# A change to a kernel

A Trainium2 kernel in raw Bass. Each change is traced through the code before it is run; then its result is given, and at the end why.

## The inputs

From the reference program:

~~~python
kernel_name = 'mk_lm_tower_d1_tok_ids1024_r4_229b86'
~~~

The reference program's inputs, by name, type and shape:

~~~text
x: int32 [64, 256]
L0_tok_freq_real_w: float32 [50257, 32]
L0_tok_freq_imag_w: float32 [50257, 32]
L0_tok_mode_weights: float32 [32]
L0_tok_phase_offset: float32 [32]
L0_tok_fte_w: float32 [64, 256]
L0_tok_fte_b: float32 [256]
L0_tok_pos_phases: float32 [1024, 256]
L0_tok_afno_wr: float32 [8, 32, 32, 32]
L0_tok_afno_wi: float32 [8, 32, 32, 32]
L0_tok_ln1_g: float32 [256]
L0_tok_ln1_b: float32 [256]
L0_tok_mlp_w1: float32 [256, 1024]
L0_tok_mlp_b1: float32 [1024]
L0_tok_mlp_w2: float32 [1024, 256]
L0_tok_mlp_b2: float32 [256]
L0_tok_ln2_g: float32 [256]
L0_tok_ln2_b: float32 [256]
L0_attn_Wq: float32 [256, 256]
L0_attn_bq: float32 [256]
L0_attn_Wk: float32 [256, 256]
L0_attn_bk: float32 [256]
L0_attn_Wv: float32 [256, 256]
L0_attn_bv: float32 [256]
L0_attn_q_conv: float32 [256, 4]
L0_attn_k_conv: float32 [256, 4]
L0_attn_v_conv: float32 [256, 4]
L0_attn_Wa: float32 [256, 16]
L0_attn_ba: float32 [16]
L0_attn_Wb: float32 [256, 16]
L0_attn_bb: float32 [16]
L0_attn_Wg: float32 [256, 256]
L0_attn_bg: float32 [256]
L0_attn_gn_scale: float32 [256]
L0_attn_gn_bias: float32 [256]
L0_attn_Wo: float32 [256, 256]
L0_attn_bo: float32 [256]
L0_ffn_ternary_weight: int32 [256, 256]
L0_ffn_bias: float32 [256]
L0_ffn_act_scale: float32 []
~~~

## The kernel

This version passes the check below. Parts that the changes do not touch are left out, as marked.

~~~python
import math
from contextlib import ExitStack
import concourse.bass as bass
import numpy as np
from concourse import mybir
FP32 = mybir.dt.float32
BF16 = mybir.dt.bfloat16
FP16 = mybir.dt.float16
INT32 = mybir.dt.int32
ALU = mybir.AluOpType
ACT = mybir.ActivationFunctionType
AX = mybir.AxisListType
P = 128
# ... lines 14 to 19 left out
def done(n):
    return n + 1 + HEAD_START
def stored_to(n):
    return 16 * (n + 1)
class Steps:
    def __init__(self, eng, sem):
        self.eng, self.sem, self.base, self.n = eng, sem, 0, 0
    def at(self, base):
# ... lines 28 to 32 left out
def turns(eng, stages, items, unroll=SLOTS, head=0, between=None, own={}):
    most = max(lag for _, lag in stages) + head
    def turn(k, start):
        for stage, lag in (own.get(k, stages) if isinstance(k, int) else stages):
            if not isinstance(k, int) or 0 <= k - lag < items:
# ... lines 38 to 49 left out
class Scope:
# ... lines 51 to 61 left out
    def sem(self, name):
        self.held.append(self.nc.alloc_semaphore(f"{self.tag}_{name}"))
        return self.held[-1]
    def sems(self, name, n=SLOTS):
        return [self.sem(f"{name}{i}") for i in range(n)]
# ... lines 67 to 82 left out
class Ahead:
    def __init__(self, s, sems, mixed_sb, dims):
        T, TB, DH, G = dims["T"], dims["TB"], dims["D"] // dims["NH"], dims["B"] * dims["NH"] // P
        whole = mixed_sb[:].rearrange("p h b r m -> p (h b r m)")
        n, m = G * DH * TB, G * T
        self.k = whole[:, 0:n].rearrange("p (g e t) -> p g e t", g=G, e=DH)
# ... lines 89 to 93 left out
        self.sems = sems
        self.k_loaded, self.ab_loaded = sems.sems("k_loaded", G - 1), sems.sem("ab_loaded")
ROW_SCALE, WEIGHT_MAX = 1024.0, 16384.0
class Constants:
    def __init__(self, kept, dims):
        B, D = dims["B"], dims["D"]
        H2, NT = D // P, 2 * dims["T"] // P
        at = 0
        def take(words, dt=FP32):
            nonlocal at
            at += words
            view = kept[:, at - words:at]
# ... lines 106 to 114 left out
def embed_and_transform(nc, d, dims, modes_sb, afno_sb, halves, spare):
    B, T, D, M = dims["B"], dims["T"], dims["D"], dims["M"]
    TH, H2, F = T // P, D // P, 2 * M
    FLY, IDS = 4, 4
    HK, NH = dims["H"] // P, dims["NH"]
# ... lines 120 to 124 left out
    with ExitStack() as ctx:
# ... lines 126 to 157 left out
        ids_loaded = s.sems("ids_loaded", IDS)
        gather_gate, turn_gate = s.sem("gather_gate"), s.sem("turn_gate")
        gathered = s.sems("gathered", FLY)
# ... lines 161 to 167 left out
        stored = s.sems("stored", FLY)
        matrices_loaded = s.sem("matrices_loaded")
        with nc.Block() as block:
            @block.sync
            def _(sp):
                for at in range(IDS - 1):
                    sp.dma_start(id_slot[:, at], d["ids"][:, at * FLY * TH:(at + 1) * FLY * TH]).then_inc(ids_loaded[at], 16)
# ... lines 175 to 210 left out
            def _(pool):
# ... lines 212 to 218 left out
                def gather(b, at, slot):
                    pool.wait_ge(rows_turned, done(b - FLY))
                    pool.sem_inc(gather_gate, 1)
                    for c in range(TH):
                        n = slot * TH + c
                        pool.indirect_dma_start(rows[:, slot, c], None, d["table"],
                                                bass.IndirectOffsetOnAxis(id_slot[:, at, n:n + 1], axis=0))\
                            .then_inc(gathered[slot], 16)
                with pool.Fori(0, B // FLY // IDS) as k:
                    for at in range(IDS):
                        pool.wait_ge(ids_loaded[at], k * 16 + 16)
                        for slot in range(FLY):
                            gather((k * IDS + at) * FLY + slot, at, slot)
            @block.vector
            def _(dve):
# ... lines 234 to 281 left out
                def prepare(k):
# ... lines 283 to 286 left out
                    elif k == 9:
                        take_max(0, ALU.max, halves.maxes, w1_scaled)
                    elif k == 12:
                        take_max(1, ALU.min, halves.mins, wp_whole)
                    elif k == 15:
# ... lines 292 to 294 left out
                    elif k == 18:
# ... lines 296 to 298 left out
                    elif k == 21:
# ... lines 300 to 307 left out
                    elif k == 27:
# ... lines 309 to 313 left out
                    elif k == 31:
# ... lines 315 to 320 left out
            def _(act):
# ... lines 322 to 331 left out
                def load_ids(b, at):
                    act.wait_ge(rows_turned, done(b - (IDS - 1) * FLY - 1))
                    act.dma_start(id_slot[:, at], d["ids"][:, bass.ds(b * TH, FLY * TH)]).then_inc(ids_loaded[at], 16)
# ... lines 335 to 346 left out
                def prepare(k):
# ... lines 348 to 353 left out
                    elif k == 24:
# ... lines 355 to 357 left out
                    elif k == 28:
                        nc.scalar.activation(halves.wp[:, 0], wp_whole, ACT.Copy, scale=scale_cols[:, 2, 1:2]).then_inc(w_high, 1)
                turns(act, [(copy_rows, 0), (copy_modes, 2)], B, FLY * IDS, head=30, between=prepare)
                for at in range(IDS):
                    act.wait_ge(ids_loaded[at], stored_to(B // FLY // IDS - (at == IDS - 1)))
            @block.tensor
            def _(pe):
# ... lines 365 to 393 left out
                def prepare(k):
# ... lines 395 to 403 left out
                    elif k == 17:
                        pe.wait_ge(max_taken, 1)
                        nc.tensor.transpose(p_max[0:2, 0:P], halves.maxes[:], ident[:]).then_inc(max_turned, 1)
                    elif k == 20:
# ... lines 408 to 410 left out
def mix_modes(nc, dims, modes_sb, afno_sb, mixed_sb):
    B, D, M = dims["B"], dims["D"], dims["M"]
    H2, G = D // P, MODES_AT_ONCE
    NG = M // G
    with ExitStack() as ctx:
# ... lines 416 to 421 left out
        with nc.Block() as block:
            @block.tensor
            def _(pe):
                for h in range(H2):
                    for i in range(NG // SLOTS):
                        for slot in range(SLOTS):
                            n = h * NG + i * SLOTS + slot
                            pe.wait_ge(shrunk, done(n - SLOTS))
                            for g in range(G):
                                out = p_mix[slot][:, g * 2 * B:(g + 1) * 2 * B]
                                for part in range(2):
                                    first = (i * SLOTS + slot) * (G * 3) + g * 3 + 1 - part
                                    parts = modes_sb[:, h, first:first + 2, :].rearrange("p c b -> p (c b)")
# ... lines 435 to 454 left out
def layers(nc, d, dims, mixed_sb, halves, ahead):
    B, T, D, M, H = dims["B"], dims["T"], dims["D"], dims["M"], dims["H"]
    NH, TB = dims["NH"], dims["TB"]
    H2, NP, HK = D // P, B // 2, H // P
    NT = 2 * T // P
# ... lines 460 to 464 left out
    DH, G = D // NH, B * NH // P
    HALVES = ((0, 0), (0, 1), (1, 0))
    USES = NQ + H2 + 1
    with ExitStack() as ctx:
# ... lines 469 to 507 left out
        res_loaded = s.sems("res_loaded")
# ... lines 509 to 520 left out
        h_stored = s.sems("h_stored")
        proj_done, pre_ready, conv_step, conv_done, silu_done = (s.sem("proj_done"), s.sem("pre_ready"),
                                                                 s.sem("conv_step"), s.sem("conv_done"), s.sem("silu_done"))
        gate_ready, ab_ready = s.sem("gate_ready"), s.sem("ab_ready")
        conv_stored, gate_stored, ab_stored = s.sems("conv_stored", NQ), s.sem("gate_stored"), s.sem("ab_stored")
# ... lines 526 to 528 left out
        with nc.Block() as block:
            @block.sync
            def _(sp):
# ... lines 532 to 554 left out
                def store_gates(i, slot):
                    sp.wait_ge(gate_ready, done(i * H2 + H2 - 1))
                    sp.dma_start(d["gate"][bass.ds(i, 1)].rearrange("a p c t -> p (a c) t"), gate[:]).then_inc(gate_stored, 16)
                    sp.wait_ge(ab_ready, done(i))
# ... lines 559 to 561 left out
                def store_qkv(i, slot):
                    for n in range(NQ):
                        kind, hf = n // H2, n % H2
                        sp.wait_ge(silu_done, done(i * NQ + n))
                        for bb in range(1 if isinstance(i, int) and i == NP - 1 else 2):
# ... lines 567 to 570 left out
                def load_keys(i, slot):
                    if isinstance(i, int) and i == NP - 1:
# ... lines 573 to 586 left out
            def _(pool):
# ... lines 588 to 605 left out
                def row(n):
                    return rows[:, n:n + 1, :].broadcast_to([P, NT, D])
# ... lines 608 to 638 left out
                for g in range(G - 1):
# ... lines 640 to 642 left out
                    for rows_left in (DH // 2, DH // 4, DH // 8):
# ... lines 644 to 648 left out
            def _(dve):
# ... lines 650 to 667 left out
                def row(n):
                    return rows[:, n:n + 1, :].broadcast_to([P, NT, D])
# ... lines 670 to 686 left out
                def low_half(sems, i, slot, x, halves):
                    high, turned, split = sems
# ... lines 689 to 758 left out
            def _(act):
                for sm in (x2_high, xn_high, gelu_done, pre_ready, silu_done, gate_ready, ab_ready, *normed):
# ... lines 761 to 785 left out
                def project_rest(i, slot):
# ... lines 787 to 790 left out
                    nc.scalar.activation(ab[:], p_proj[NQ][0:2 * NH, :], ACT.Identity, bias=bab[:],
                                         scale=scale_cols[0:2 * NH, 3, 1:2]).then_inc(ab_ready, 1)
# ... lines 793 to 799 left out
                def activate(i, slot):
                    for n in range(NQ):
                        act.wait_ge(conv_done, done(i * NQ + n))
                        nc.scalar.activation(conv_out[:, n], conv_out[:, n], ACT.Silu).then_inc(silu_done, 1)
                        if isinstance(i, int) and i == NP - 1:
# ... lines 805 to 829 left out
            def _(pe):
# ... lines 831 to 837 left out
                def inverse(i, slot):
                    pe.wait_ge(mix_t_ready, done(i))
                    pe.wait_ge(x2_ready, done(i - 1))
                    if not isinstance(i, int) or i >= 3:
# ... lines 842 to 876 left out
                def project(i, uses):
                    pe.wait_ge(xn_turned, stored_to(i + SLOTS))
                    for n in uses:
                        if n == 2:
                            pe.wait_ge(ab_ready, done(i - 1))
                        elif n == 3:
                            pe.wait_ge(gate_ready, done((i - 1) * H2))
                        elif 4 <= n < USES - 1:
                            pe.wait_ge(pre_ready, done(i * NQ + n - 4))
                        out = p_proj[n][:, :] if n != NQ else p_proj[n][0:2 * NH, :]
                        for c in range(H2):
                            if n == NQ:
                                at, width = 4 * H2 * D + c * 2 * NH, 2 * NH
                            else:
                                m = n if n < NQ else n - 1
                                at, width = (m // H2 * H2 + c) * D + (m % H2) * P, P
                            for m, (of_w, of_x) in enumerate(HALVES):
                                last = nc.tensor.matmul(out.rearrange("p (j t) -> p j t", t=P), wp[:, of_w, at:at + width], xnt[:, of_x, :, c],
# ... lines 895 to 904 left out
def delta_scan(nc, d, dims, ahead, kept, qs, o_done):
    B, T, NH, TB, D = dims["B"], dims["T"], dims["NH"], dims["TB"], dims["D"]
    DH = D // NH
    G, NTB = B * NH // P, T // TB
    GC = G // 2
# ... lines 910 to 912 left out
    EQ = DH // QUARTERS
    assert SEG == 4 and NTB % SLOTS == 0 and GC == 4
    with ExitStack() as ctx:
        s = Scope(nc, ctx, "scan")
        ident = s.sb("ident", [P, P])
        s.held, ahead.sems.held = s.held + ahead.sems.held, []
        q = s.sb("q", [P, SLOTS, G, DH, TB])
        keys = [ahead.k, s.sb("k", [P, G, DH, TB])[:]]
        v = s.sb("v", [P, SLOTS, G, DH, TB])
        o = s.sb("o", [P, SLOTS, G, DH, TB])
        alpha, k_scale = ahead.alpha, ahead.beta
        v_scale = kept[:].rearrange("p (g t) -> p g t", g=G)
        half = s.sb("half", [P, G])
        squares = s.sb("squares", [P, 2, DH, TB])
        small = s.sb("small", [P, 4, 2, TB])
        inv_q = s.sb("inv_q", [P, SLOTS, G, TB])
        k_factor = s.sb("k_factor", [P, TB])
        uk = [s.sb(f"uk{x}", [P, GC, DH, DH]) for x in range(2)]
        Sq = s.sb("Sq", [P, SLOTS, DH, 2, G, DH])
        r = [s.sb(f"r{x}", [P, GC, DH]) for x in range(2)]
        u = [s.sb(f"u{x}", [P, GC, DH]) for x in range(2)]
        unused = s.sb("unused", [P, 2, DH * TB])
        sums = s.sb("sums", [P, 2, G, NTB + 1])
        tot = s.sb("tot", [P, 6, G])
        scales = s.sb("scales", [P, 2, G])
        S = [s.ps(f"S{x}", [P, GC, DH, DH]) for x in range(2)]
        Sk = s.ps("Sk", [P, GC, DH, DH])
        p_o = [s.ps(f"p_o{i}", [P, 512]) for i in range(SLOTS)]
        H2, BG = D // P, B // G
        late = Constants(kept, dims)
        stage = k_scale.rearrange("p g t -> p (g t)")
        tern = stage[:, 0:H2 * D].bitcast(INT32)
        ternf = stage[:, H2 * D:2 * H2 * D]
        rest = stage[:, 2 * H2 * D:3 * H2 * D]
        rows = stage[:, 3 * H2 * D:3 * H2 * D + D]
        folds = squares[:].rearrange("p k e t -> p (k e t)")
        row_part = folds[:, 0:D // 2].bitcast(BF16)
        spread = folds[:, D:D + H2 * P + BG]
# ... lines 951 to 957 stand in the diff
        squared, summed, rooted, normed = s.sem("squared"), s.sem("summed"), s.sem("rooted"), s.sem("normed")
        folded, first_step = s.sem("folded"), s.sem("first_step")
        inverted, inv_kept, factored = s.sem("inverted"), s.sem("inv_kept"), s.sem("factored")
        k_scaled, v_scaled = s.sem("k_scaled"), s.sem("v_scaled")
        prod = [s.sem(f"prod{x}") for x in range(2)]
        red = [s.sem(f"red{x}") for x in range(2)]
        u_ready = [s.sem(f"u_ready{x}") for x in range(2)]
        uk_ready = [s.sem(f"uk_ready{x}") for x in range(2)]
        decayed = [s.sem(f"decayed{x}") for x in range(2)]
        state = [s.sem(f"state{x}") for x in range(2)]
        by_q_ready = [s.sem(f"by_q_ready{x}") for x in range(2)]
        o_summed, o_ready, o_totalled = s.sem("o_summed"), s.sem("o_ready"), s.sem("o_totalled")
        o_stored = s.sems("o_stored")
        LOWEST = -60.0
        ALPHA_MIN = 1.0 / (1.0 + math.exp(-LOWEST))
        s_gate = s.sem("s_gate")
        a_gate, v_gate, e_gate, p_gate = s.sem("a_gate"), s.sem("v_gate"), s.sem("e_gate"), s.sem("p_gate")
        var_ready, t_step, scales_ready = s.sem("var_ready"), s.sem("t_step"), s.sem("scales_ready")
        qs_loaded, late_loaded, late_step, ended_early, last_squared = (s.sem("qs_loaded"), s.sem("late_loaded"), s.sem("late_step"),
                                                                       s.sem("ended_early"), s.sem("last_squared"))
        batch_ready, spread_done, end_step = s.sem("batch_ready"), s.sem("spread_done"), s.sem("end_step")
        LATE, LAST = NTB - 1, TB - 2 * SEG
        early_q = Sq[:, 1].rearrange("p e t g d -> p (e t g d)")[:, 0:2 * G * TB].rearrange("p (n g t) -> p n g t", n=2, g=G)
        first_factor = ahead.sums
        def groups(x):
            return slice(x * GC, (x + 1) * GC)
        def tile_of(kind, slot):
            return (q[:, slot], keys[slot], v[:, slot])[kind]
        def over_d(kind, slot, gs, t):
            return tile_of(kind, slot)[:, gs, :, bass.ds(t, 1)].broadcast_to([P, gs.stop - gs.start, DH, DH])
        def last_step(tb, sg, st, slot):
            if isinstance(sg, int) and sg * SEG + st == 0:
                return tb * TB - 1, 1 - slot, TB - 1
            return tb * TB + sg * SEG + st - 1, slot, sg * SEG + st - 1
        def tiles(eng, segment, unrolled=False):
            def tile(tb, slot, before, after):
                segment(tb, 0, slot, before, after)
                with eng.Fori(1, G) as sg:
                    segment(tb, sg, slot, True, after)
# ... lines 997 to 1000 left out
            if unrolled:
                for sg in range(G):
                    segment(NTB - 1, sg, 1, True, False)
            else:
                tile(NTB - 1, 1, True, False)
        def steady(n):
            return small[:, n]
        with nc.Block() as block:
            @block.sync
            def _(sp):
# ... lines 1011 to 1013 left out
                sp.dma_start(keys[0][:, G - 1].rearrange("p e t -> p (e t)"), last).then_inc(k_loaded, 16)
# ... lines 1015 to 1017 left out
                def load_first(kind, g, landed):
                    src = d["qkv"][kind, 0, g * (B // G):(g + 1) * (B // G)].rearrange("b (h e) t -> (b h) (e t)", h=NH)
                    sp.dma_start(tile_of(kind, 0)[:, g].rearrange("p e t -> p (e t)"), src).then_inc(landed[g], 16)
                def load_group(tb, g, slot):
                    sp.wait_ge(squared, done(tb * G + g - 1))
                    for kind in range(3):
                        src = d["qkv"][kind, bass.ds(tb, 1), bass.ds(g * (B // G), B // G)].rearrange("a b (h e) t -> (b h) (a e t)", h=NH)
                        dst = tile_of(kind, slot)[:, bass.ds(g, 1)]
                        sp.dma_start(dst.rearrange("p a e t -> p (a e t)"), src).then_inc(group_loaded, 16)
                def store(tb, g, slot):
                    sp.wait_ge(o_ready, done(tb * PAIRS + PAIRS - 1))
                    sp.sem_inc(s_gate, 1)
                    dst = d["o"][bass.ds(g * (B // G), B // G), :, bass.ds(tb * TB, TB)].rearrange("b (h e) t -> (b h) e t", h=NH)
                    last = isinstance(tb, int) and tb == NTB - 1
                    sp.dma_start(dst, o[:, slot, bass.ds(g, 1)].rearrange("p a e t -> p (a e) t"))\
                        .then_inc(o_done[g] if last else o_stored[slot], 16)
                def tile(tb, slot, before):
                    if before:
                        for x in range(2):
                            sp.wait_ge(by_q_ready[x], done(tb * TB - 1))
                    load_group(tb + 1, 0, 1 - slot)
                    if before:
                        store(tb - 1, 0, 1 - slot)
                    with sp.Fori(1, G) as g:
# ... lines 1042 to 1053 stand in the diff
                        tile(k * SLOTS + 1 + w, (1 + w) % SLOTS, True)
                for g in range(G):
                    store(NTB - 2, g, 0)
                sp.wait_ge(v_scaled, done(NTB * G - 1))
                sp.wait_ge(k_scaled, done(NTB * G - 1))
                sp.dma_start(tern.rearrange("p (c n) -> p c n", c=H2), d["ternary"].rearrange("(c p) n -> p c n", p=P)).then_inc(late_loaded, 16)
                sp.dma_start(rows, d["ffn_bias"]).then_inc(late_loaded, 16)
                sp.dma_start(late.wo, d["wo"].rearrange("(c p) n -> p c n", p=P)).then_inc(late_loaded, 16)
                sp.dma_start(spread, d["spread"]).then_inc(late_loaded, 16)
                sp.dma_start(late.gn, d["gn"]).then_inc(late_loaded, 16)
                sp.dma_start(late.half, d["half"][:, 0:2 * T // P]).then_inc(late_loaded, 16)
                for g in range(G // 2):
                    store(NTB - 1, g, 1)
                sp.wait_ge(o_stored[0], G * stored_to(NTB // SLOTS))
                sp.wait_ge(o_stored[1], G * stored_to(NTB // SLOTS - 1))
            @block.gpsimd
            def _(pool):
                for sm in (normed, factored, v_scaled):
                    pool.sem_inc(sm, HEAD_START)
                pool.sem_inc(normed, G)
                pool.sem_inc(factored, G)
                pool.wait_ge(k_loaded, 16)
                nc.gpsimd.tensor_tensor(o[:, 1, G - 1], keys[0][:, G - 1], keys[0][:, G - 1], ALU.mult).then_inc(k_squared, 1)
                pool.wait_ge(loaded, 32)
                pool.wait_ge(ab_ready, 1)
                def fold(p, levels):
                    pool.wait_ge(squared, done(p))
                    for level in levels:
                        rows = DH >> (level + 1)
# ... lines 1083 to 1093 left out
                def factor_k(p, tb, g, inv):
                    pool.wait_ge(inverted, done(p))
                    pool.wait_ge(k_scaled, done(p - 1))
                    pool.sem_inc(p_gate, 1)
                    nc.gpsimd.tensor_tensor(k_factor[:], inv[:, 1],
                                            k_scale[:, bass.ds(g, 1), bass.ds(tb * TB, TB)].rearrange("p a t -> p (a t)"),
                                            ALU.mult).then_inc(factored, 1)
                def scale_k(p, g, slot):
                    pool.wait_ge(factored, done(p))
                    rows = keys[slot][:, bass.ds(g, 1)].rearrange("p a e t -> p (a e) t")
                    nc.gpsimd.tensor_tensor(rows, rows, k_factor[:].rearrange("p (a t) -> p a t", a=1).broadcast_to([P, DH, TB]), ALU.mult)\
                        .then_inc(k_scaled, 1)
                def scale_v(tb, g, slot):
                    vs = v[:, slot, bass.ds(g, 1)].rearrange("p a d t -> p (a d) t")
                    nc.gpsimd.tensor_tensor(vs, vs, v_scale[:, bass.ds(g, 1), bass.ds(tb * TB, TB)].broadcast_to([P, DH, TB]), ALU.mult)\
                        .then_inc(v_scaled, 1)
                def difference(x, n, t, slot):
                    pool.wait_ge(red[x], n + 1)
                    nc.gpsimd.tensor_tensor(u[x][:], v[:, slot, groups(x), :, bass.ds(t, 1)].rearrange("p g d a -> p g (d a)"),
                                            r[x][:], ALU.subtract).then_inc(u_ready[x], 1)
                def outer(x, n, t, slot, first=False):
                    if first:
                        pool.sem_inc(u_ready[x], 1)
                    else:
                        pool.wait_ge(u_ready[x], n + 1)
                    for bank in range(2):
                        gs = slice(bank * 2, bank * 2 + 2)
# ... lines 1121 to 1127 stand in the diff
                    if n == 0:
                        nc.gpsimd.memset(late.ones, 1.0)
                        later(nc.gpsimd.memset(late.row_parts, 0.0))
                        pool.wait_ge(late_loaded, 6 * 16)
                    elif n == 1:
                        later(nc.gpsimd.tensor_tensor(rows, rows, qs[:, 2:3].broadcast_to([P, D]), ALU.mult))
                    elif n in (2, 5, 8):
                        later(nc.gpsimd.tensor_copy(row_part, rows))
                        at = (n - 2) // 3 * 32
                        later(nc.gpsimd.tensor_copy(late.row_parts[at:at + 1], row_part[at:at + 1]))
                    elif n in (3, 6):
                        later(nc.gpsimd.tensor_copy(rest[:, 0:D], row_part))
                    elif n in (4, 7):
                        later(nc.gpsimd.tensor_tensor(rows, rows, rest[:, 0:D], ALU.subtract))
                def late_integers(n):
                    part = late.parts[:, min(max(n - 2, 0) // 3, 2)].rearrange("p c n -> p (c n)")
                    if n == 0:
                        later(nc.gpsimd.tensor_copy(ternf, tern))
                    elif n == 1:
                        later(nc.gpsimd.tensor_scalar(ternf, ternf, -1.0, 1.0, ALU.add, ALU.mult))
                    elif n in (2, 5, 8):
                        later(nc.gpsimd.tensor_copy(part, ternf))
                    elif n in (3, 6):
                        later(nc.gpsimd.tensor_copy(rest, part))
                    elif n in (4, 7):
                        later(nc.gpsimd.tensor_tensor(ternf, ternf, rest, ALU.subtract))
                    elif n == 9:
                        nc.gpsimd.tensor_copy(late.identb, ident[:])
                def segment(tb, sg, slot, before, after):
                    p = (tb + 1) * G + sg
                    for st in range(SEG):
                        n, t = tb * TB + sg * SEG + st, sg * SEG + st
                        if isinstance(tb, int) and tb == LATE and t >= 8:
                            if t < 18:
                                late_rows(t - 8)
# ... lines 1163 to 1172 stand in the diff
                            if after and st == 1:
                                fold(p, range(1) if x == 0 else range(1, 4))
                            if after and st == 2 and x == 0:
                                add_eps(p, steady(1), steady(2))
                            if after and st == 3 and x == 0:
                                factor_k(p, tb + 1, sg, steady(3))
# ... lines 1179 to 1189 stand in the diff
            @block.scalar
            def _(act):
                for sm in (o_totalled, squared, rooted, inv_kept):
                    act.sem_inc(sm, HEAD_START)
                for sm in (squared, inv_kept):
                    act.sem_inc(sm, G)
                act.wait_ge(logits_clipped, 1)
                nc.scalar.activation(v_scale, v_scale, ACT.Exp, scale=-1.0).then_inc(ab_opened, 1)
                nc.scalar.activation(k_scale, k_scale, ACT.Sigmoid).then_inc(ab_opened, 1)
                nc.scalar.activation(alpha, alpha, ACT.Sigmoid).then_inc(ab_opened, 1)
                def square(p, slot, g, to):
                    act.wait_ge(summed, done(p - 1))
                    act.sem_inc(a_gate, 1)
                    for kind in range(2):
                        last = nc.scalar.activation(to[kind], tile_of(kind, slot)[:, bass.ds(g, 1)].rearrange("p a e t -> p (a e) t"), ACT.Square)
                    last.then_inc(squared, 1)
                def take_root(p, total, root):
                    act.wait_ge(summed, done(p))
                    act.wait_ge(normed, done(p - 1))
                    nc.scalar.activation(root, total, ACT.Sqrt).then_inc(rooted, 1)
                def keep_inv(p, g, slot, inv):
                    act.wait_ge(inverted, done(p))
                    nc.scalar.activation(inv_q[:, slot, bass.ds(g, 1)].rearrange("p a t -> p (a t)"), inv[:, 0], ACT.Copy).then_inc(inv_kept, 1)
                def total_early(g):
                    act.wait_ge(o_totalled, done(LATE * G + g - 1))
                    for kind, func in enumerate((ACT.Copy, ACT.Square)):
                        last = nc.scalar.activation(unused[:, kind, 0:DH * LAST].rearrange("p (e t) -> p e t", t=LAST), o[:, 1, g, :, 0:LAST], func,
# ... lines 1217 to 1226 left out
                def decay(x, n):
# ... lines 1228 to 1230 left out
                    for bank in range(2):
                        for g in (bank * 2, bank * 2 + 1):
                            last = nc.scalar.activation(S[x][:, g], S[x][:, g], ACT.Copy,
                                                        scale=alpha[:, x * GC + g, bass.ds(n, 1)])
                        last.then_inc(decayed[x], 1)
                def segment(tb, sg, slot, before, after):
                    p = (tb + 1) * G + sg
                    pair = tb * PAIRS + sg * 2
                    for st in range(SEG):
                        if after and st == 2:
                            take_root(p, steady(0), steady(1))
                        for x in range(2):
                            if isinstance(tb, int) and tb == 0 and isinstance(sg, int) and st == 0:
                                act.sem_inc(decayed[x], 2)
                            else:
                                decay(x, tb * TB + sg * SEG + st)
                            if isinstance(tb, int) and tb == LATE and sg == G - 1:
                                if st == 0 and x == 0:
                                    act.wait_ge(o_ready, done(LATE * PAIRS + LAST // 2 - 1))
                                total_early(st * 2 + x)
                        if isinstance(tb, int) and tb == 0 and isinstance(sg, int) and sg == 0 and st == 0:
                            act.wait_ge(q_summed, 1)
                            nc.scalar.activation(early_q[:, 0].rearrange("p g t -> p (g t)"), p_o[1][:, 0:G * TB], ACT.Sqrt).then_inc(q_rooted, 1)
                        if after and st == 0:
                            act.wait_ge(group_loaded, 48 * (tb * G + sg + 1))
                            square(p, 1 - slot, sg, [squares[:, kind] for kind in range(2)])
                        if after and st == 3:
                            if isinstance(sg, int) and sg == 0 and before:
                                act.wait_ge(o_ready, done(pair - 1))
                            keep_inv(p, sg, 1 - slot, steady(3))
                    if (not isinstance(tb, int) or tb > 0) and not (isinstance(tb, int) and tb == LATE and sg == G - 1):
                        total(tb - 1, sg, 1 - slot)
                    if isinstance(tb, int) and tb == LATE and sg == G - 2:
                        total(tb - 1, G - 1, 1 - slot)
                def square_q(gs):
                    for g in gs:
# ... lines 1267 to 1273 left out
                nc.scalar.activation(v_scale, v_scale, ACT.Sqrt).then_inc(ab_ready, 1)
                act.wait_ge(ab_mixed, 2)
                nc.scalar.activation(k_scale, k_scale, ACT.Sqrt).then_inc(ab_ready, 1)
# ... lines 1277 to 1280 left out
                nc.scalar.activation(unused[:].rearrange("p k n -> p (k n)").rearrange("p (g e t) -> p g e t", g=G, e=DH),
# ... lines 1282 to 1286 left out
            def _(dve):
# ... lines 1288 to 1293 left out
                def by_k(x, n, t, slot):
# ... lines 1295 to 1297 left out
                    elif not isinstance(n, int) or n > 0:
                        dve.wait_ge(red[1], n)
                    nc.vector.tensor_tensor(Sk[:], S[x][:], over_d(1, slot, groups(x), t), ALU.mult).then_inc(prod[x], 1)
                def reduce(x, n):
                    dve.wait_ge(prod[x], n + 1)
                    nc.vector.tensor_reduce(r[x][:], Sk[:].rearrange("p g e d -> p g d e"), AX.X, ALU.add).then_inc(red[x], 1)
                def by_q(x, n, t, slot, pair_slot, half_of_pair, pair):
                    dve.wait_ge(state[x], done(n))
                    dve.wait_ge(o_summed, done(pair - SLOTS))
                    nc.vector.tensor_tensor(Sq[:, pair_slot, :, half_of_pair, groups(x)].rearrange("p e g d -> p g e d"), S[x][:],
                                            over_d(0, slot, groups(x), t), ALU.mult).then_inc(by_q_ready[x], 1)
                def take_out(pair, t, slot, pair_slot):
                    dve.wait_ge(o_summed, done(pair))
                    dve.sem_inc(v_gate, 1)
                    nc.vector.tensor_tensor(o[:, slot, :, :, bass.ds(t, 2)],
                                            p_o[pair_slot][:, 0:2 * G * DH].rearrange("p (t g d) -> p g d t", t=2, g=G),
                                            inv_q[:, slot, :, bass.ds(t, 2)].rearrange("p g (a t) -> p g a t", a=1)
                                            .broadcast_to([P, G, DH, 2]), ALU.mult).then_inc(o_ready, 1)
                def segment(tb, sg, slot, before, after):
                    p = (tb + 1) * G + sg
                    pair = tb * PAIRS + sg * 2
                    opening = isinstance(sg, int)
                    for st in range(SEG):
                        n, t = tb * TB + sg * SEG + st, sg * SEG + st
                        for x in range(2):
                            if isinstance(tb, int) and tb == 0 and opening and st == 0:
                                if x == 1:
                                    scale_first_k(1)
                                dve.sem_inc(prod[x], 1)
                                dve.sem_inc(red[x], 1)
                                continue
                            if opening and st == 0:
                                dve.wait_ge(k_scaled, done(tb * G + (x + 1) * GC - 1))
                            by_k(x, n, t, slot)
                            reduce(x, n)
                            if before or st > 0:
                                m, m_slot, m_t = last_step(tb, sg, st, slot)
                                if isinstance(tb, int) and tb == 0 and opening and st == 1 and x == 0:
                                    invert_first_q()
                                by_q(x, m, m_t, m_slot, (st - 1) % SEG // 2, (st - 1) % 2, tb * PAIRS + sg * 2 + (st - 1) // 2)
                            if before and x == 0 and st % 2 == 1:
                                if opening:
                                    take_out(pair - 2 + st // 2, TB - 4 + st - 1, 1 - slot, st // 2)
                                else:
                                    if st == 1:
                                        dve.wait_ge(inv_kept, done(tb * G + G - 1))
                                        dve.wait_ge(o_stored[slot], (tb - slot) * (16 * G // SLOTS) + 16 * G)
                                        if not isinstance(tb, int) or tb > 1:
                                            dve.wait_ge(o_totalled, done((tb - 1) * G - 1))
                                    take_out(pair - 2 + st // 2, sg * SEG - 4 + st - 1, slot, st // 2)
                            if after and st == 2 and x == 1:
                                invert(p, steady(2), steady(3))
                for sm in (summed, inverted, o_ready, k_scaled):
                    dve.sem_inc(sm, HEAD_START)
                for x in range(2):
                    dve.sem_inc(by_q_ready[x], HEAD_START)
                qs_step = Steps(dve, late_step)
                dve.wait_ge(qs_loaded, 16)
                qs_step(nc.vector.tensor_scalar(qs[:, 1:2], qs[:, 0:1], 1e-5, None, ALU.max))
                qs_step(nc.vector.reciprocal(qs[:, 2:3], qs[:, 1:2]))
                dve.wait_ge(ahead.ab_loaded, 32)
                nc.vector.tensor_scalar(v_scale, alpha, LOWEST, None, ALU.max).then_inc(logits_clipped, 1)
                dve.sem_inc(summed, G - 1)
                dve.wait_ge(k_squared, 1)
                nc.vector.tensor_reduce(ahead.sums[:, G - 1], o[:, 1, G - 1].rearrange("p e t -> p t e"), AX.X, ALU.add).then_inc(summed, 1)
                dve.wait_ge(ab_opened, 2)
                nc.vector.scalar_tensor_tensor(out=v_scale, in0=v_scale, scalar=1.0, in1=k_scale,
                                               op0=ALU.add, op1=ALU.mult).then_inc(ab_mixed, 1)
                dve.wait_ge(ab_opened, 3)
                dve.wait_ge(ab_mixed, 1)
                nc.vector.scalar_tensor_tensor(out=k_scale, in0=alpha, scalar=ALPHA_MIN, in1=k_scale,
                                               op0=ALU.max, op1=ALU.mult).then_inc(ab_mixed, 1)
                dve.wait_ge(rooted, done(G - 1))
# ... lines 1371 to 1386 stand in the diff
                                            ALU.mult).then_inc(k_scaled, GC)
                def invert_first_q():
                    dve.wait_ge(q_rooted, 1)
                    nc.vector.tensor_scalar(early_q[:, 1], early_q[:, 0], 1e-6, None, ALU.add).then_inc(first_step, 1)
                    dve.wait_ge(first_step, 3)
                    nc.vector.reciprocal(inv_q[:, 0], early_q[:, 1]).then_inc(q_inverted, 1)
                    dve.wait_ge(q_inverted, 1)
                scale_first_k(0)
                tiles(dve, segment)
                ends = Steps(dve, end_step)
                last_two = small[:].rearrange("p n k t -> p (n k t)").rearrange("p (t g d) -> p t g d", t=2, g=G)
                def last_output(x):
                    dve.wait_ge(state[x], done(T - 1))
                    dve.wait_ge(red[1], T)
                    ends(nc.vector.tensor_tensor(Sk[:], S[x][:], over_d(0, 1, groups(x), TB - 1), ALU.mult))
                    ends(nc.vector.tensor_reduce(last_two[:, 1, groups(x)], Sk[:].rearrange("p g e d -> p g d e"), AX.X, ALU.add))
                def last_but_one(x):
                    dve.wait_ge(by_q_ready[x], done(T - 2))
                    ends(nc.vector.tensor_reduce(last_two[:, 0, groups(x)], Sq[:, 1, :, 0, groups(x)].rearrange("p e g d -> p g d e"),
                                                 AX.X, ALU.add))
                last_output(0)
                take_out(T // 2 - 2, TB - 4, 1, 0)
                last_but_one(0)
                last_output(1)
                last_but_one(1)
                nc.vector.tensor_tensor(o[:, 1, :, :, TB - 2:TB], last_two.rearrange("p t g d -> p g d t"),
                                        inv_q[:, 1, :, TB - 2:TB].rearrange("p g (a t) -> p g a t", a=1).broadcast_to([P, G, DH, 2]),
                                        ALU.mult).then_inc(o_ready, 1)
                count = 1.0 / (T * DH)
# ... lines 1416 to 1428 left out
                step.at(6)
# ... lines 1430 to 1433 left out
                nc.vector.tensor_tensor(to, scales[:].rearrange("p (a k) g -> p a (k g)", a=1).broadcast_to([P, BG, 2 * G]),
                                        spread[:, H2 * P:H2 * P + BG].rearrange("p (l a) -> p l a", a=1).broadcast_to([P, BG, 2 * G]),
# ... lines 1436 to 1445 left out
            def _(pe):
# ... lines 1447 to 1451 left out
                for e in range(DH):
                    last = nc.tensor.matmul(p_o[1][:, 0:G * TB], ident[:], o[:, 0, :, e, :], start=(e == 0), stop=(e == DH - 1))
                last.then_inc(q_summed, 1)
                def add(x, n):
                    for bank in range(2):
                        pe.wait_ge(uk_ready[x], n * 2 + bank + 1)
                        pe.wait_ge(decayed[x], n * 2 + bank + 1)
                        last = nc.tensor.matmul(S[x][:, bank * 2:bank * 2 + 2].rearrange("p g e d -> p (g e d)"), ident[:],
                                                uk[x][:, bank * 2:bank * 2 + 2].rearrange("p g e d -> p (g e d)"), start=isinstance(n, int) and n == 0, stop=True, skip_group_check=True)
                    last.then_inc(state[x], 1)
                def sum_quarter(pair, slot, quarter):
# ... lines 1463 to 1467 left out
                    for e in range(quarter * EQ, (quarter + 1) * EQ):
                        last = nc.tensor.matmul(p_o[slot][:, 0:2 * G * DH], ident[:], Sq[:, slot, e].rearrange("p t g d -> p (t g d)"),
                                                start=(e == 0), stop=(e == DH - 1))
# ... lines 1471 to 1496 left out
def finish(nc, d, dims, late, qs, stores, o_done):
    B, T, NH, D = dims["B"], dims["T"], dims["NH"], dims["D"]
# ... lines 1499 to 1501 left out
    with ExitStack() as ctx:
# ... lines 1503 to 1514 left out
        st = {k: s.sb(k, [P, FLY, *sh]) for k, sh in (("stats", [NT, 6]), ("mv", [NT, 2]), ("vare", [NT]), ("nmean", [NT]),
# ... lines 1516 to 1519 left out
        in_loaded, hid_loaded = s.sems("in_loaded", FLY), s.sems("hid_loaded", LONG)
# ... lines 1521 to 1524 left out
        out_stored = s.sems("out_stored", LONG)
        v_gate, p_gate, a_gate, t_gate = s.sem("v_gate"), s.sem("p_gate"), s.sem("a_gate"), s.sem("t_gate")
        with nc.Block() as block:
            @block.sync
            def _(sp):
                def load(i, long):
                    slot = long % FLY
                    sp.wait_ge(projected, done(i - FLY))
                    if isinstance(i, int) and i in (0, FLY):
# ... lines 1534 to 1540 left out
                    if not isinstance(i, int) or i >= LONG:
# ... lines 1542 to 1554 left out
            def _(pool):
# ... lines 1556 to 1563 left out
                def scales(i, long):
# ... lines 1565 to 1568 left out
                    steps.at(i * 3)
                    vare, nmean, rstd, rq, shift = (st[k][:, slot] for k in ("vare", "nmean", "rstd", "rq", "shift"))
                    nc.gpsimd.tensor_scalar(vare, st["mv"][:, slot, :, 1], EPS, 1.0, ALU.add, ALU.mult)
                    steps(nc.gpsimd.tensor_scalar(nmean, st["mv"][:, slot, :, 0], -1.0, 0.0, ALU.mult, ALU.add))
                    steps(nc.gpsimd.tensor_tensor(rstd, vare, half, ALU.pow))
                    steps(nc.gpsimd.tensor_tensor(rq, rstd, qs[:, 2:3].broadcast_to([P, NT]), ALU.mult))
# ... lines 1575 to 1577 left out
            def _(dve):
                for sm in (h2_ready, stats_done, mv_ready, xq_ready, out_ready):
                    dve.sem_inc(sm, HEAD_START)
                def residual(i, long):
# ... lines 1582 to 1591 left out
                    for j in range(NT):
                        last = nc.vector.bn_stats(st["stats"][:, slot, j], hid[:, long, j])
# ... lines 1594 to 1597 left out
                    for j in range(NT):
                        last = nc.vector.bn_aggr(st["mv"][:, slot, j], st["stats"][:, slot, j])
# ... lines 1600 to 1620 left out
            def _(act):
# ... lines 1622 to 1634 left out
                def scale_x(i, long):
# ... lines 1636 to 1638 left out
                    for j in range(NT):
                        last = nc.scalar.activation(xs[:, slot, j], hid[:, long, j], ACT.Identity,
                                                    bias=st["shift"][:, slot, j:j + 1], scale=st["rq"][:, slot, j:j + 1])
# ... lines 1642 to 1648 left out
            def _(pe):
                for sm in (projected, turned, multiplied):
                    pe.sem_inc(sm, HEAD_START)
                def bias(to):
                    nc.tensor.matmul(to[:, :], ones, row_parts.rearrange("p (k n) -> p k n", k=1).broadcast_to([P, 2, D]), start=True, stop=False,
# ... lines 1654 to 1687 left out
def layout(inputs):
    x = np.asarray(inputs["x"])
    B, T = x.shape
# ... lines 1691 to 1706 left out
    G = MODES_AT_ONCE
# ... lines 1708 to 1723 left out
    NH, KC = attn["Wa"].shape[1], attn["q_conv"].shape[1]
    def by_partition(a):
        return a.reshape(-1, P, *a.shape[1:]).swapaxes(0, 1).reshape(P, -1)
    out |= {
        "rows": np.broadcast_to(np.stack([tok["ln1_g"], tok["ln1_b"], tok["mlp_b2"], tok["ln2_g"], tok["ln2_b"], attn["bo"]]),
# ... lines 1729 to 1743 left out
    out |= {
# ... lines 1745 to 1747 left out
        "ffn_bias": np.broadcast_to(ffn["bias"], (P, D)).copy(),
        "ternary": np.ascontiguousarray(ffn["ternary_weight"].T),
        "act_scale": np.broadcast_to(ffn["act_scale"], (P, 1)).copy(),
    }
    return out, dict(B=B, T=T, D=D, M=M, V=V, H=H, NH=NH, KC=KC, TB=32)
def scratch_shapes(dims):
    B, T, D, NH, TB = (dims[k] for k in ("B", "T", "D", "NH", "TB"))
# ... lines 1755 to 1762 left out
def program(nc, d, dims):
    B, D, M = dims["B"], dims["D"], dims["M"]
# ... lines 1765 to 1767 left out
    with ExitStack() as ctx:
# ... lines 1769 to 1771 left out
        with ExitStack() as outer:
            halves = Halves(Scope(nc, outer, "halves"), mixed_sb, dims)
            with ExitStack() as inner:
                first = Scope(nc, inner, "first")
                modes_sb = first.sb("modes", [P, D // P, 3 * M, B])
                afno_sb = first.sb("afno", [P, (D // P) * (M // MODES_AT_ONCE), MODES_AT_ONCE, 2, P])
# ... lines 1778 to 1782 left out
        o_done = stores.sems("o_done", B * dims["NH"] // P)
# ... lines 1784 to 1797 left out
~~~

## The check

Each version is built for the chip and then run in the instruction-level simulator with its race detector on. The run must end, and the outputs must be finite and agree with the reference within bounds. A version can fail by a data race, a semaphore race, a deadlock, NaN or inf, wrong values, a read of memory that it has not written, or a refusal by the build. The simulator fills memory that was never written with NaN and refuses most reads of bytes that still belong to an earlier tile.

## Change 1, to the kernel above

~~~diff
--- before.py
+++ after.py
@@ -951,7 +951,8 @@
         by_batch = folds[:, 2 * D + BG:2 * D + BG + 2 * P]
         loaded = s.sem("loaded")
         logits_clipped, ab_opened, ab_mixed, ab_ready = (s.sem("logits_clipped"), s.sem("ab_opened"), s.sem("ab_mixed"), s.sem("ab_ready"))
-        v_opened = s.sem("v_opened")
+        v_opened, first_k_scaled = s.sems("v_opened"), s.sem("first_k_scaled")
+        first_k = small[:].rearrange("p n k t -> p (n k t)")[:, 0:G * DH].rearrange("p (g e) -> p g e", g=G)
         k_loaded, v_loaded, q_loaded, group_loaded = s.sem("k_loaded"), s.sems("v_loaded", G), s.sems("q_loaded", G), s.sem("group_loaded")
         k_squared, q_squared, q_summed, q_rooted, q_inverted = (s.sem("k_squared"), s.sem("q_squared"), s.sem("q_summed"),
                                                                 s.sem("q_rooted"), s.sem("q_inverted"))
@@ -1042,12 +1043,10 @@
                         load_group(tb + 1, g, 1 - slot)
                         if before:
                             store(tb - 1, g, 1 - slot)
-                for g in range(GC):
+                for g in range(G):
                     load_first(2, g, v_loaded)
                 for g in range(G):
                     load_first(0, g, q_loaded)
-                for g in range(GC, G):
-                    load_first(2, g, v_loaded)
                 tile(0, 0, False)
                 with sp.Fori(0, (NTB - 2) // SLOTS) as k:
                     for w in range(SLOTS):
@@ -1121,7 +1120,9 @@
                         at = slice(x * GC + bank * 2, x * GC + bank * 2 + 2)
                         us = u[x][:, gs] if not first else v[:, 0, at, :, 0]
                         us = us.rearrange("p g (a d) -> p g a d", a=1).broadcast_to([P, 2, DH, DH])
-                        nc.gpsimd.tensor_tensor(uk[x][:, gs], us, over_d(1, slot, at, t), ALU.mult).then_inc(uk_ready[x], 1)
+                        k = over_d(1, slot, at, t) if not first else \
+                            first_k[:, at].rearrange("p g (e a) -> p g e a", a=1).broadcast_to([P, 2, DH, DH])
+                        nc.gpsimd.tensor_tensor(uk[x][:, gs], us, k, ALU.mult).then_inc(uk_ready[x], 1)
                 later = Steps(pool, late_step)
                 later.at(2)
                 def late_rows(n):
@@ -1163,10 +1164,14 @@
                             else:
                                 late_integers(t - 18)
                         for x in range(2):
-                            if isinstance(sg, int) and sg == 0 and st == 0:
+                            first = isinstance(tb, int) and tb == 0 and isinstance(sg, int) and sg == 0 and st == 0
+                            if first:
+                                pool.wait_ge(v_opened[x], 1)
+                            elif isinstance(tb, int) and tb == 0 and isinstance(sg, int) and sg == 0:
+                                pool.wait_ge(k_scaled, done((x + 1) * GC - 1))
+                            elif isinstance(sg, int) and sg == 0 and st == 0:
                                 pool.wait_ge(v_scaled, done(tb * G + (x + 1) * GC - 1))
                                 pool.wait_ge(k_scaled, done(tb * G + (x + 1) * GC - 1))
-                            first = isinstance(tb, int) and tb == 0 and isinstance(sg, int) and st == 0
                             if not first:
                                 difference(x, n, t, slot)
                             outer(x, n, t, slot, first)
@@ -1179,11 +1184,8 @@
                                 scale_k(p, sg, 1 - slot)
                             if after and st == 3 and x == 1:
                                 scale_v(tb + 1, sg, 1 - slot)
-                pool.sem_inc(v_scaled, GC)
-                for g in range(GC, G):
-                    pool.wait_ge(v_loaded[g], 16)
-                    scale_v(0, g, 0)
-                pool.wait_ge(v_opened, 1)
+                pool.sem_inc(v_scaled, G)
+                pool.wait_ge(first_k_scaled, 1)
                 tiles(pool, segment, unrolled=True)
                 pool.wait_ge(t_step, 5)
                 nc.gpsimd.tensor_tensor(scales[:, 0], tot[:, 5], half[:], ALU.pow).then_inc(t_step, 1)
@@ -1371,16 +1373,21 @@
                 nc.vector.tensor_scalar(ahead.sums[:, G - 1], ahead.sums[:, G - 1], 1e-6, None, ALU.add).then_inc(first_step, 1)
                 dve.wait_ge(first_step, 1)
                 nc.vector.reciprocal(ahead.inv[:, G - 1], ahead.sums[:, G - 1]).then_inc(inverted, G)
-                dve.wait_ge(ab_ready, 1)
-                for g in range(GC):
-                    dve.wait_ge(v_loaded[g], 16)
-                nc.vector.tensor_tensor(v[:, 0, 0:GC], v[:, 0, 0:GC],
-                                        v_scale[:, 0:GC, 0:TB].rearrange("p g (a t) -> p g a t", a=1).broadcast_to([P, GC, DH, TB]),
-                                        ALU.mult).then_inc(v_opened, 1)
                 dve.wait_ge(inverted, done(G - 1))
                 dve.wait_ge(ab_ready, 2)
                 nc.vector.tensor_tensor(first_factor, ahead.inv, k_scale[:, :, 0:TB], ALU.mult).then_inc(first_step, 1)
                 dve.wait_ge(first_step, 2)
+                nc.vector.tensor_tensor(first_k, keys[0][:, :, :, 0], first_factor[:, :, 0:1].broadcast_to([P, G, DH]), ALU.mult)\
+                    .then_inc(first_k_scaled, 1)
+                dve.wait_ge(first_k_scaled, 1)
+                def open_v(x):
+                    for g in range(x * GC, (x + 1) * GC):
+                        dve.wait_ge(v_loaded[g], 16)
+                    nc.vector.tensor_tensor(v[:, 0, groups(x)], v[:, 0, groups(x)],
+                                            v_scale[:, groups(x), 0:TB].rearrange("p g (a t) -> p g a t", a=1).broadcast_to([P, GC, DH, TB]),
+                                            ALU.mult).then_inc(v_opened[x], 1)
+                open_v(0)
+                open_v(1)
                 def scale_first_k(x):
                     nc.vector.tensor_tensor(keys[0][:, groups(x)], keys[0][:, groups(x)],
                                             first_factor[:, groups(x)].rearrange("p g (a t) -> p g a t", a=1).broadcast_to([P, GC, DH, TB]),
~~~

### Trace

1. The hunks, in order.
- Semaphores: `v_opened` becomes two (one per x). `first_k_scaled` is new. `first_k` is a view of the front of `small`.
- SP: all `v_loaded` groups are issued before the `q_loaded` groups.
- Pool `outer`: the first step takes its k operand from `first_k`.
- Pool `segment`: at tb=0, sg=0, st=0 the wait is `v_opened[x]`. At st 1..3 it is `k_scaled` for x. Other tiles keep both old waits.
- Pool prologue: `v_scaled` is bumped by G. The `scale_v(0, g, 0)` calls and the `v_opened` wait go, and a `first_k_scaled` wait comes.
- DVE: the old half-tile v scaling and the `ab_ready` 1 wait go. `first_k`, `open_v(0)` and `open_v(1)` are added before `scale_first_k`.

2. Sizes. GC is asserted 4, so G=8. A PSUM bank holds 512 fp32, and `add` covers two groups of DH*DH in one matmul, which fits DH=16. `small` is [P,4,2,32], 256 words. `first_k` takes G*DH=128 words, which are exactly `steady(0)` and `steady(1)`. No space is added. `keys[0][:, :, :, 0]` is [P,8,16], and `first_factor[:, :, 0:1].broadcast_to([P, G, DH])` is the same shape. All are SBUF fp32, legal on DVE. In `outer`, `first_k[:, at]` is [P,2,16] rearranged to [P,2,16,1] and broadcast to [P,2,16,16], with e before d as in `over_d`. Shapes hold.

3. Is `first_k` written before it is read? The writer is DVE, after `dve.wait_ge(first_step, 2)`, with `.then_inc(first_k_scaled, 1)`. Pool waits `first_k_scaled` at 1 before `tiles`. It is written and ordered. It reads unscaled keys, and DVE waits `first_k_scaled` before `scale_first_k(0)` overwrites those keys. The product k times factor is formed once, so the value equals the old scaled k at t=0.

4. Who overwrites `first_k`? At st=1 Pool folds (the bodies are left out), ACT then roots `steady(0)` into `steady(1)`, and Pool adds eps. The later fold levels come at st=1, x=1, after `difference(1, 1)`, which waits `red[1]` at 2. That reduction follows `by_k(1,1)`, whose state input comes from PE's `add(1,0)`, which waits `uk_ready[1]` at 2. Both reads by `outer(1,0)` are complete by then. The chain for x=0 is the same with `red[0]`. ACT's root waits `summed`, later still. The overlay closes on those waits.

5. v. DVE waits `v_loaded[0..3]` then scales groups 0..3, and 4..7 likewise. Pool waits `v_opened[x]` before reading `v[:, 0, at, :, 0]`. `v_scale` is ready, since ACT's square root for it increments `ab_ready` before the one for k, and DVE waits 2. ACT is strict FIFO. Every group is scaled once, in disjoint halves.

6. Counts. `v_scaled` was GC by `sem_inc` plus four `scale_v` calls, which is 8. Now it is `pool.sem_inc(v_scaled, G)`, which is 8. At tb=1 the wait for x=0 is done(11), as before, and SP's final done(NTB*G-1) is also unchanged. `first_step` keeps its 1, 2, 3. `k_scaled` gets GC twice from DVE, and Pool's done(3) and done(7) match. Pool adds to it only after `factor_k`, which waits done(7), so no early filling occurs.

7. Deadlock? Pool's st=0 needs `v_opened[0]` and `v_opened[1]`, both issued by DVE before `tiles`. The v loads on SP wait on nothing in the printed lines. Loading q later delays only `q_summed`, which DVE needs at st=1, and the q loads sit before SP's `tile(0, 0, False)`. No cycle is seen.

8. What else did the removed waits carry? In the old version Pool's first outer step waited `k_scaled` done((x+1)*GC-1), done(3) for x=0. That outer led to `uk_ready[0]`, to PE's `state[0]`, and to DVE's `by_k(0, 1)`. So DVE learned through Pool and PE that its own `scale_first_k(0)` had completed. The new outer waits only `v_opened[0]` and `first_k_scaled`, both raised before `scale_first_k(0)` is issued.

9. Does DVE have another wait between them? The new DVE stream is:
- `open_v(1)`
- `scale_first_k(0)`, writing `keys[0][:, 0:4]`
- `tiles`, st=0: `sem_inc` of `prod[0]` and `red[0]`, then `scale_first_k(1)`, then `sem_inc` of `prod[1]` and `red[1]`, each x ending in `continue`
- st=1, x=0: `by_k(0, 1, 1, 0)`, reading `over_d(1, 0, groups(0), 1)`, which is `keys[0][:, 0:4]`.

The `continue` skips the `if opening and st == 0` wait on `k_scaled`, and at st=1 that condition is false. The visible wait in `by_k` is `dve.wait_ge(red[1], n)` with n=1, met by the plain `dve.sem_inc(red[1], 1)`. The skill page on PSUM says an increment on a sequencer instruction fires after dispatch and is not a completion signal. The first lines of `by_k` are left out. By its use they hold the state wait, which for n=1 comes from `add(0, 0)` and does not cover the scaling.

10. Is queue order enough? The VectorE page says the drain does not make a same-engine read-after-write safe and that a semaphore is needed. It also measured one intervening op as removing the stale read, and `scale_first_k(1)` does intervene. The silicon value may thus be right, but a race detector asks for an ordering edge. The kernel waits on its own DVE results elsewhere: `first_step`, `prod[x]`, `q_inverted`.

11. The x=1 half. `by_k(1, 1)` reads groups 4..7 after `reduce(0, 1)` waited `prod[0]` at 2. `by_k(0, 1)` completes after `scale_first_k(1)` on the FIFO engine, so this half is covered. Only groups 0..3 at t=1 are exposed. Pool's own reads at st=1 are covered by its new `k_scaled` wait.

12. Weighing. Values, counts, shapes and the overlay hold. The one gap is DVE's write of `keys[0][:, 0:4]` by `scale_first_k(0)` against its read in `by_k(0, 1)`. The order once went through Pool's `k_scaled` wait and has now been moved past the first outer step. It sits in straight-line code on every run. The doubt is whether the detector accepts DVE's own `sem_inc` or the unseen lines of `by_k` as ordering. The forecast is a data race.

Verdict before the run: it fails with a data race (chance of passing: 36 in 100).

### Result

The version failed with a data race.

~~~text
RaceCondition: Single-core race (core 0)
READ(mixed_modes) without proper synchronization with prior op WRITE(mixed_modes) which is DVE instruction #2174, but this READ is only synchronized with DVE instructions through #2172.
Prior Instruction I-9666 : DVE TensorTensor out=[dt.float32@mixed_modes_set:[[8192, 128], [1, 2048]]] in=[dt.float32@mixed_modes_set:[[8192, 128], [1, 2048]], dt.float32@mixed_norms_set:[[512, 128], [32, 4], [0, 16], [1, 32]]] op=AluOpType.mult  update:S[scan_k_scaled]+=4
Current Instruction I-9674 : DVE TensorTensor wait:S[scan_red1]>=1 out=[dt.float32@scan_Sk_set:[[1024, 128], [1, 1024]]] in=[dt.float32@scan_S0_set:[[1024, 128], [1, 1024]], dt.float32@mixed_modes_set+1:[[8192, 128], [32, 64], [0, 16]]] op=AluOpType.mult  update:S[scan_prod0]++1
~~~

## Trying a fix

Steps 8 and 9 found it: I-9666, write #2174 with `S[scan_k_scaled]+=4`, is `scale_first_k(0)`. I-9674 is `by_k(0, 1)`; it shows only `S[scan_red1]>=1`, its DVE order stops at #2172. The reader needs a `k_scaled` wait, placed after the opening steps' `continue`.

~~~diff
--- before.py
+++ after.py
@@ -1329,5 +1329,5 @@
                                 dve.sem_inc(red[x], 1)
                                 continue
-                            if opening and st == 0:
+                            if opening and (st == 0 or (st == 1 and isinstance(tb, int) and tb == 0)):
                                 dve.wait_ge(k_scaled, done(tb * G + (x + 1) * GC - 1))
                             by_k(x, n, t, slot)
~~~

At tb=0, st=1 DVE now waits for `done(3)` before `by_k(0, 1)` and `done(7)` before `by_k(1, 1)`. Both `scale_first_k` calls are already issued and supply GC each, so neither wait can deadlock. Pool's first addition follows its own `done(7)` wait, so no count is filled early. The main risk is a second race that the first hid, in `first_k` over `small`, where the fold bodies are left out. Chance of passing: 85 in 100.

The patched version passed the check.

The run confirms that the added `k_scaled` wait orders the pair, and that the feared second race over `small` does not show; the patched version was not run on a chip. The patch cures the fault and keeps every part of the change. Its x=1 wait repeats an order that step 11 already found, so it was not needed for this race, and it gives up no overlap of the two scalings. No other printed place needs mending.

## Why change 1 failed

The rule that decides the case is that queue order on DVE is not completion: a read after a write on the same engine needs a wait or an explicit drain between them. It comes from the message and from the Trainium skill's VectorE page. Before the change, the order ran through Pool's `k_scaled` wait, `uk_ready[0]` and PE's `state[0]`.

On a chip (not run), `scale_first_k(1)` stands between write and read. The VectorE page measured one intervening DVE op as removing the stale read, so likely only the checker objects. That page still counts a same-engine read-after-write as needing a semaphore.

The trace in hindsight. Steps 8 and 9 decided it, and they hold. The message settles step 12's doubt: neither the `sem_inc` nor the unseen lines of `by_k` order the pair.

Recounted: `first_k` 8·16 = 128 of 256 words; `v_scaled` 8 before and after; done(11) at tb=1; `k_scaled` done(3) and done(7); `red[1]` at 2 in step 4.

Step 7's "delays only `q_summed`" is too narrow: PE's matmuls that sum q are issued before its first `add`, so q loaded later also holds back `state[x]`. No cycle follows from that, and it plays no part in the race.

Step 4 rested partly on left-out fold bodies, and steps 4 and 9 on a state wait in `by_k` inferred from its use. The patched version keeps the `small` overlay and passes, which bears out step 4's closing.

To carry over. When a consumer on another engine is given an early private copy of a value, check whether its old wait also carried the producer engine's own write back to that engine's later reads, and whether any guard skipped for the first step still covers them.
